# A change to a kernel

A Trainium2 kernel in raw Bass. Each change is traced through the code before it is run; then its result is given, and at the end why.

## The inputs

From the reference program:

~~~python
kernel_name = 'mk_vit_tower_cls_d1_tok_img1024_r4_9b51c9'
~~~

The reference program's inputs, by name, type and shape:

~~~text
x: float32 [16, 64, 256, 4]
cls_tok: float32 [1, 1, 256]
L0_tok_Wq_w: float32 [64, 64]
L0_tok_Wq_b: float32 [64]
L0_tok_Wk_w: float32 [64, 64]
L0_tok_Wk_b: float32 [64]
L0_tok_Wv_w: float32 [64, 64]
L0_tok_Wv_b: float32 [64]
L0_tok_w_bias: float32 [256, 256]
L0_tok_out_w: float32 [256, 256]
L0_tok_out_b: float32 [256]
L0_tok_ln_g: float32 [256]
L0_tok_ln_b: float32 [256]
L0_tok_local_mask: bool [256, 256]
L0_attn_W_in: float32 [256, 256]
L0_attn_b_in: float32 [256]
L0_attn_W_r: float32 [256, 256]
L0_attn_b_r: float32 [256]
L0_attn_W_i: float32 [256, 256]
L0_attn_b_i: float32 [256]
L0_attn_W_out: float32 [256, 256]
L0_attn_b_out: float32 [256]
L0_attn_log_a: float32 [256]
L0_ffn_Wfc_s: float32 [256, 1024]
L0_ffn_bfc_s: float32 [1024]
L0_ffn_Wproj_s: float32 [1024, 256]
L0_ffn_bproj_s: float32 [256]
L0_ffn_Wr: float32 [256, 8]
L0_ffn_Wfc: float32 [8, 256, 1024]
L0_ffn_bfc: float32 [8, 1024]
L0_ffn_Wproj: float32 [8, 1024, 256]
L0_ffn_bproj: float32 [8, 256]
~~~

## The kernel

This version passes the check below. Parts that the changes do not touch are left out, as marked.

~~~python
import concourse.bass as bass
from concourse import mybir
from contextlib import ExitStack
def vit_tower(nc, x, cls_tok, w_proj, bias_t, mask_t, out_w, ln_g, ln_b, w_in, w_r, w_i,
              w_out, b_in, b_r, b_i, b_out, log_a, w_route, fc_w, fc_b, pj_w, pj_b, out):
    F32, F32R, I32, U32, U8 = (mybir.dt.float32, mybir.dt.float32r, mybir.dt.int32,
                               mybir.dt.uint32, mybir.dt.uint8)
    ALU, ACT, AX = mybir.AluOpType, mybir.ActivationFunctionType, mybir.AxisListType
    P = 128
    NIMG, C, LH = x.shape
    H = w_proj.shape[1]
    L = LH // H
    D = C
    M = H * D
    LT, FT = L // P, M // P
    KA = C + 1
    NE = w_route.shape[1]
    HID = fc_w.shape[2]
    HT = HID // P
    BLK = L
    TOK = NIMG * L + 1
    SEQ = L + 1
    CLS_ROW = NIMG * SEQ
    TAIL_ROW = CLS_ROW + 1
    LIST_BLKS = (TOK + BLK - 1) // BLK + 1
    LIST = LIST_BLKS * BLK
    DUMP = NE * LIST
    SBLK = NIMG + 1
    MIN_BLKS = 2
    MAX_BLK = 2 * TOK // BLK + MIN_BLKS * NE
    FIRST_E, GATE_DIFF, GATE2, OUT_ROW = M, M + 1, M + 2, M + 3
    W = M + 4
    EPS = 1e-5
    BIG = 3e38
    v_rows = nc.dram_tensor("v_rows", (DUMP + 2 * P, W), F32, kind="Internal").ap()
    ctx = ExitStack()
    with ctx:
        memory = ctx
        def sb(name, shape, dt=F32):
            return memory.enter_context(nc.sbuf_tensor(name, shape, dt))
        def sem(name):
            return ctx.enter_context(nc.semaphore(name))
        def ps(name, shape):
            return ctx.enter_context(nc.psum_tensor(name, shape, F32))
        ident = sb("ident", [P, P])
        ones_pp = sb("ones_pp", [P, P])
        before = sb("before", [P, P])
# ... lines 48 to 63 left out
        W1H = [sb(f"w1h{i}", [P, FT, HID], F32R) for i in range(2)]
        W1L = [sb(f"w1l{i}", [P, FT, HID], F32R) for i in range(2)]
        W2H = [sb(f"w2h{i}", [P, HT, M], F32R) for i in range(2)]
        W2L = [sb(f"w2l{i}", [P, HT, M], F32R) for i in range(2)]
# ... lines 68 to 70 left out
        G_SLOTS = 4
        g_act = sb("g_act", [P, G_SLOTS, BLK])
        GH = sb("GH", [P, HT, BLK], F32R)
        GL = sb("GL", [P, HT, BLK], F32R)
        XH = [sb(f"xh{i}", [P, FT, BLK], F32R) for i in range(2)]
        XL = [sb(f"xl{i}", [P, FT, BLK], F32R) for i in range(2)]
        yb = sb("yb", [P, 2, M])
        run = sb("run", [P, NE])
# ... lines 79 to 96 left out
        ends_i = sb("ends_i", [P, NE], I32)
# ... lines 98 to 102 left out
        CXH = sb("CXH", [P, FT, 2], F32R)
        CXL = sb("CXL", [P, FT, 2], F32R)
        c_h1 = sb("c_h1", [1, M])
        c_y = sb("c_y", [1, M])
# ... lines 107 to 127 left out
        X = [sb(f"x{i}", [KA, LH]) for i in range(2)]
        E = sb("E", [P, LT, 2 * M])
        tanh_q = sb("tanh_q", [P, LT, M])
        XR = [sb(f"xr{i}", [P, LT, M]) for i in range(2)]
        rden = sb("rden", [P, LT, M])
        Y = sb("Y", [P, LT, M])
        YT = sb("YT", [P, FT, L])
        H0 = [sb(f"h0_{i}", [P, LT, M]) for i in range(2)]
        H1 = [sb(f"h1_{i}", [P, LT, M]) for i in range(2)]
        U = sb("U", [P, LT, M])
        V = [sb(f"v{i}", [P, LT, W]) for i in range(2)]
        UTH = sb("UTH", [P, FT, L], F32R)
        UTL = sb("UTL", [P, FT, L], F32R)
        TR = sb("TR", [P, FT, L])
        TI = sb("TI", [P, FT, L])
        A = sb("A", [P, FT, L])
        S = sb("S", [P, FT, L])
        HS = sb("HS", [P, FT, L])
# ... lines 146 to 165 left out
        CV = sb("CV", [P, W])
# ... lines 167 to 169 left out
        R = sb("R", [P, 2, W])
        info = sb("info", [P, 2, 4])
# ... lines 172 to 179 left out
        ps_t = ps("ps_t", [P, FT, L])
# ... lines 181 to 186 left out
        fc_loop = [ps_proj[:, 0, :], ps_proj[:, 2, :]]
        y_loop = [ps_nd[:, 0, 0:M], ps_nd[:, 1, 0:M]]
# ... lines 189 to 194 left out
        ones_in_x, base_stored = sem("ones_in_x"), sem("base_stored")
# ... lines 196 to 220 left out
        expert_done = sem("expert_done")
        bounds_ready, ends_ready, where_ready = sem("bounds_ready"), sem("ends_ready"), sem("where_ready")
        count_dve, tails_stored = sem("count_dve"), sem("tails_stored")
        rows_loaded, info_read, pt_ready, xh_ready, xl_ready = (
            sem("rows_loaded"), sem("info_read"), sem("pt_ready"), sem("xh_ready"), sem("xl_ready"))
        fc_ready, gelu_done, gh_done, gl_done = (sem("fc_ready"), sem("gelu_done"), sem("gh_done"),
                                                 sem("gl_done"))
        y_ps, y_done, yt_done, sum_done = sem("y_ps"), sem("y_done"), sem("yt_done"), sem("sum_done")
        info_done, added = sem("info_done"), sem("added")
        cls_base, cls_out = sem("cls_base"), sem("cls_out")
        lnb_loaded, lines, route_w = sem("lnb_loaded"), sem("lines"), sem("route_w")
        lg_copied, lg_done, mask_done, dif_done = (sem("lg_copied"), sem("lg_done"),
                                                   sem("mask_done"), sem("dif_done"))
        seconds_stored = sem("seconds_stored")
        run_ready, sel_done = sem("run_ready"), sem("sel_done")
        carried, hx_done = sem("carried"), sem("hx_done")
        cls_row1, cls_s = sem("cls_row1"), sem("cls_s")
        DEPTH = 5
        PEEL = DEPTH + DEPTH % 2
        def steps(step):
            def over(eng):
                for t in range(PEEL):
                    step(t, t % 2)
                with eng.Fori(PEEL // 2, NIMG // 2) as pair:
                    step(pair * 2, 0)
                    step(pair * 2 + 1, 1)
                for t in range(NIMG, NIMG + DEPTH - 1):
                    step(t, t % 2)
            return over
        def live(n):
            return not isinstance(n, int) or 0 <= n < NIMG
        def after(eng, semaphore, value):
            if not isinstance(value, int) or value > 0:
                eng.wait_ge(semaphore, value)
        def at_most(value, limit):
            return min(value, limit) if isinstance(value, int) else value
        CONSTS = 14
        CLS_MASK, CLS_ROUTE, ROUTE = 16, 28, 16
        def dve_wait(dve, semaphore, value, use="dve"):
            dve.wait_ge(semaphore, value)
            if not isinstance(value, int):
                dve.memset(carrier[use][:], 0.0)
        def pool_wait(pool, semaphore, value, use="pool"):
            pool.wait_ge(semaphore, value)
            if not isinstance(value, int):
                half = minus_half[0:1, 0:1]
                return pool.tensor_tensor(carrier[use][:], half, half, ALU.add)
        def flat(buf):
            return buf[:].rearrange("p a b -> p (a b)")
        def over_lt(a):
            return a[:].unsqueeze(1).to_broadcast([P, LT, a.shape[1]])
        def over_e(a):
            return a.unsqueeze(2).to_broadcast([P, LT, NE])
        W_LOADS = 5
        GATE_W = (w_r, w_i, w_in)
        halves = ((0, 0), (1, 0), (0, 1))
        def store_base(sp, n):
            sp.wait_ge(sum_done, n + 1)
            dst = out[bass.ds(n * SEQ + 1, L), :].rearrange("(a p) m -> p a m", p=P)
            sp.dma_start(dst, yb[:]).then_inc(base_stored, 16)
        def mixer_sync(sp):
            def load_x(n, par):
                after(sp, proj_ready, LT * (n - 1))
                sp.dma_start(X[par][0:C, :], x[n]).then_inc(x_loaded[par], 16)
# ... lines 285 to 310 left out
            def step(t, par):
                if live(t) and not (isinstance(t, int) and t < 2):
                    load_x(t, par)
                if live(t - 5):
                    store_base(sp, t - 5)
            return step
        def experts_sync(sp):
            def rows(b):
                return v_rows[bass.ds(b * BLK, BLK), :].rearrange("(p a) m -> p a m", a=2)
            def load_rows(b, source):
                after(sp, pt_ready, b)
                after(sp, info_read, b)
                sp.dma_start(R[:], rows(source)).then_inc(rows_loaded, 16)
            store_base(sp, NIMG - 1)
            sp.wait_ge(ends_ready, 1)
            for e in range(NE):
                end = sp.value_load(ends_i[0:1, e:e + 1], min_val=e * LIST, max_val=e * LIST + TOK)
                sp.dma_start(v_rows[bass.ds(end, BLK), :].rearrange("(p a) m -> p a m", a=2),
                             tail_rows[:]).then_inc(tails_stored, 16)
            sp.wait_ge(tails_stored, 16 * NE)
            sp.wait_ge(cls_scattered, 32)
            for i in range(2):
                sp.wait_ge(scattered[i], 16 * 2 * LT * (NIMG // 2))
            load_rows(0, 0)
            sp.wait_ge(cls_base, 1)
            sp.dma_start(out[CLS_ROW:CLS_ROW + 1, :], c_y[:]).then_inc(base_stored, 16)
            sp.wait_ge(where_ready, 1)
            end = sp.value_load(bounds[0:1, NE:NE + 1], min_val=MIN_BLKS * NE,
                                max_val=MAX_BLK)
            with sp.Fori(1, end) as b:
                source = sp.value_load(where_i[0:1, bass.ds(b, 1)], min_val=0,
                                       max_val=NE * LIST_BLKS - 1)
                load_rows(b, source)
            sp.wait_ge(pt_ready, end)
            sp.wait_ge(info_read, end)
            sp.dma_start(R[:], rows(0)).then_inc(rows_loaded, 16)
            sp.wait_ge(added, end * 32 + 32)
            sp.wait_ge(rows_loaded, end * 16 + 16)
            sp.dma_start(c_y[:], out[CLS_ROW:CLS_ROW + 1, :]).then_inc(cls_out, 16)
            sp.wait_ge(cls_out, 16)
            first_rows = out[0:NIMG * SEQ, :].rearrange("(n s) m -> n s m", s=SEQ)[:, 0, :]
            sp.dma_start(first_rows.rearrange("(a n) m -> a n m", a=1),
                         c_y[:].unsqueeze(1).to_broadcast([1, NIMG, M])).then_inc(cls_out, 16)
            sp.wait_ge(cls_out, 32)
            sp.wait_ge(base_stored, 16 * (NIMG + 1))
        def expert_of(w, g):
            if isinstance(g, int):
                return w[g]
            return w[bass.ds(g, 1)].rearrange("a c n -> (a c) n")
        def fc_of(g):
            return expert_of(fc_w, g).rearrange("(k p) n -> p k n", p=P)
        def pj_of(g):
            return expert_of(pj_w, g).rearrange("(j p) m -> p j m", p=P)
        def load_stage(pool, g):
            if not isinstance(g, int) or g > 0:
                pool_wait(pool, w_split, g, "stage")
            pool.dma_start(stage1[:], fc_of(g)).then_inc(staged, 16)
            pool.dma_start(stage2[:], pj_of(g)).then_inc(staged, 16)
        def load_high(pool, g, i):
            if not isinstance(g, int) or g > 1:
                pool_wait(pool, expert_done, g - 1, "set")
            pool.dma_start(W1H[i][:], fc_of(g)).then_inc(high_loaded, 16)
            pool.dma_start(W2H[i][:], pj_of(g)).then_inc(high_loaded, 16)
            pool.dma_start(fcb[i][:], expert_of(fc_b, g)).then_inc(biases_loaded[i], 16)
            pool.dma_start(pjb[i][:], expert_of(pj_b, g).to_broadcast([P, M])
                           ).then_inc(biases_loaded[i], 16)
        PARTS = 4
        def split_low(pool, g, i, part=None):
            if part in (None, 0):
                pool.wait_ge(staged, g * 32 + 32)
                pool.wait_ge(high_loaded, g * 32 + 32)
            for q in range(PARTS) if part is None else (part,):
                stage, high, low = ((stage1, W1H, W1L), (stage2, W2H, W2L))[q * 2 // PARTS]
                n = 2 * FT * HID // PARTS
                cols = slice((q % (PARTS // 2)) * n, (q % (PARTS // 2) + 1) * n)
                last = pool.tensor_tensor(flat(low[i])[:, cols], flat(stage)[:, cols],
                                          flat(high[i])[:, cols].bitcast(F32), ALU.subtract)
            if part in (None, PARTS - 1):
                last.then_inc(w_split, 1)
        def inv_std(pool, i, n):
            pool.wait_ge(mv_done[i], LT * (n + 1))
            pool.tensor_tensor(ve[i][:], mv[i][:, :, 1], eps[:], ALU.add).then_inc(ve_done[i], 1)
            pool.wait_ge(ve_done[i], n + 1)
            after(pool, [hn_done, u_ready, v_ready][i], LT * n)
            pool.tensor_tensor(rstd[i][:], ve[i][:], minus_half[:], ALU.pow
                               ).then_inc(rstd_done[i], 1)
        def scatter(pool, source, where_to, semaphore):
            pool.indirect_dma_start(out=v_rows, out_offset=bass.IndirectOffsetOnAxis(
                ap=where_to, axis=0), in_=source, in_offset=None).then_inc(semaphore, 16)
        def mixer_pool(pool):
# ... lines 401 to 424 left out
            def cls_inv_std(i, count):
                pool.wait_ge(cls_dve, count)
                pool.tensor_tensor(c_ve[i][:, 0:1], c_mv[i][:, 1:2], eps[0:1, 0:1], ALU.add
                                   ).then_inc(cls_pool, 1)
                pool.wait_ge(cls_pool, 2 * i + 1)
                pool.tensor_tensor(c_rs[i][:, 0:1], c_ve[i][:, 0:1], minus_half[0:1, 0:1], ALU.pow
                                   ).then_inc(cls_pool, 1)
# ... lines 432 to 436 left out
            for i in range(3):
                pool.tensor_tensor(gates_l[i][:], gates_raw[i], gates_h[i][:].bitcast(F32),
                                   ALU.subtract).then_inc(gate_w_split, 1)
            def step(t, par):
                if live(t - 3):
                    inv_std(pool, 2, t - 3)
                if live(t - 1):
# ... lines 444 to 446 left out
                    if isinstance(n, int) and n == 0:
                        pool.wait_ge(w_loaded, 16 * W_LOADS)
                        pool.wait_ge(lnb_loaded, 16)
                    for i, (bc, semaphore, done) in enumerate((
                            (lng_bc, (hn_done, LT * (n + 1)), hg_done),
                            (lnb_bc, (hg_done, n + 1), h0_done))):
# ... lines 453 to 480 left out
        def experts_pool(pool):
            load_stage(pool, 2)
            def add_rows(b):
                pool.wait_ge(carried, b * 2 + 1)
                pool_wait(pool, added, b * 32 + 32).then_inc(carried, 1)
                pool.wait_ge(carried, b * 2 + 2)
                pool_wait(pool, y_done, b * 2 + (2 * SBLK + 2), "y").then_inc(carried, 1)
                for a in range(2):
                    pool.indirect_dma_start(
                        out=out, out_offset=bass.IndirectOffsetOnAxis(ap=rows_to[:, a:a + 1],
                                                                      axis=0),
                        in_=yb[:, a, :], in_offset=None, compute_op=ALU.add).then_inc(added, 16)
            def expert(g, i, first, end, prefetch):
                if prefetch:
                    load_high(pool, g + 1, 1 - i)
                add_rows(first)
                if prefetch:
                    split_low(pool, g + 1, 1 - i)
                if prefetch == 2:
                    load_stage(pool, g + 2)
                with pool.Fori(first + 1, end) as b:
                    add_rows(b)
            def limits(g):
                first = pool.value_load(bounds[0:1, bass.ds(g - 1, 1)], min_val=0,
                                        max_val=MAX_BLK - MIN_BLKS)
                end = pool.value_load(bounds[0:1, bass.ds(g, 1)], min_val=MIN_BLKS,
                                      max_val=MAX_BLK)
                return first, end
            pool.wait_ge(bounds_ready, 1)
            pool.wait_ge(base_stored, 16 * (NIMG + 1))
            pool.tensor_tensor(carrier["start"][:], minus_half[0:1, 0:1], minus_half[0:1, 0:1],
                               ALU.add).then_inc(carried, 1)
            with pool.Fori(0, NE // 2 - 1) as pair:
                for i in (1, 0):
                    g = pair * 2 + (2 - i)
                    expert(g, i, *limits(g), 2)
            expert(NE - 1, 1, *limits(NE - 1), 1)
            expert(NE, 0, *limits(NE), 0)
        def split_product(pe, dst, w, cols, x, width=None):
            parts = [(a, b, k) for a, b in halves for k in range(FT)]
            for q, (a, b, k) in enumerate(parts):
                rhs = x[b][:, k, :] if width is None else x[b][:, k, 0:width]
                last = pe.matmul(dst, w[a][:, k, cols], rhs, start=(q == 0),
                                 stop=(q == len(parts) - 1))
            return last
        def fc(pe, b, i, j, xs, banks):
            if j >= len(banks):
                pe.wait_ge(gelu_done, b * HT + (j - len(banks) + 1))
            split_product(pe, banks[j % len(banks)], (W1H[i], W1L[i]), slice(j * P, (j + 1) * P), xs
                          ).then_inc(fc_ready, 1)
        def project_hidden(pe, b, i, j, banks):
            pe.wait_ge(gl_done, b * HT + (j + 1))
            for a in range(2):
                for q, (g, w) in enumerate(((GH, W2H), (GH, W2L), (GL, W2H))):
                    last = pe.matmul(banks[a], g[:, j, a * P:(a + 1) * P], w[i][:, j, :],
                                     start=(j == 0 and q == 0), stop=(j == HT - 1 and q == 2))
                if j == HT - 1:
                    last.then_inc(y_ps, 1)
        LAG = 3
        def mixer_tensor(pe):
            def columns(row, dst):
                for k in range(FT):
                    for c in range(2):
                        last = pe.matmul(dst[:, 2 * k + c:2 * k + c + 1],
                                         row[0:1, k * P:(k + 1) * P], ones_pp[0:1, 0:1],
                                         start=True, stop=True)
                return last
            def cls_a():
                pe.wait_ge(consts, CONSTS)
                pe.wait_ge(cls_dve, 3)
                columns(c_u, ps_ip[:, 0, :]).then_inc(cls_pe, 1)
                pe.wait_ge(gate_w_split, 6)
                pe.wait_ge(cls_dve, 4)
                for i in range(3):
                    for e in range(FT):
                        dst = ps_ri[:, i // 2, ((i % 2) * FT + e) * 2:((i % 2) * FT + e) * 2 + 2]
                        last = split_product(pe, dst, (gates_h[i], gates_l[i]),
                                             slice(e * P, (e + 1) * P), (c_uh, c_ul))
                last.then_inc(cls_pe, 1)
            def cls_b():
                pe.wait_ge(cls_dve, 7)
                pe.wait_ge(hx_done, 1)
                for k in range(FT):
                    last = pe.matmul(ps_h[0:1, 0, :], c_h[:, k:k + 1], wout_sb[:, k, :],
                                     start=(k == 0), stop=(k == FT - 1))
                last.then_inc(cls_pe, 1)
            def cls_c():
                pe.wait_ge(cls_dve, 10)
                pe.wait_ge(b_done, FT)
                columns(CV, ps_ip[:, 0, :]).then_inc(cls_pe, 1)
                pe.wait_ge(cls_dve, 11)
                pe.wait_ge(prep, 8)
                pe.wait_ge(tanh_done, FT)
                for q, (b, k) in enumerate([(b, k) for b in range(2) for k in range(FT)]):
                    last = pe.matmul(ps_lg[0:2, 0, :], (CXH, CXL)[b][:, k, :], route_hl[:, k, :],
                                     start=(q == 0), stop=(q == 2 * FT - 1))
                last.then_inc(cls_pe, 1)
            def cls_d():
                pe.wait_ge(route_dve, CLS_MASK)
                pe.wait_ge(tanh_done, 2 * FT)
                pe.matmul(ps_tot, ones_r[:], rmask[:, 0, :], start=True, stop=True
                          ).then_inc(cls_pe, 1)
            def head_view(par, lt, h):
                return X[par].rearrange("c (l h) -> c l h", h=H)[:, lt * P:(lt + 1) * P, h]
            def project(n, par, lt):
                pe.wait_ge(x_loaded[par], 8 * (n - par) + 16)
                after(pe, ekv_done, LT * n + lt)
                if lt == 0 and live(n - 5):
                    pe.wait_ge(gelu_done, HT * (n - 4))
                for h in range(H):
                    last = pe.matmul(ps_proj[:, h, :], head_view(par, lt, h), wproj[:, h, :],
                                     start=True, stop=True)
                last.then_inc(proj_ready, 1)
            def transposes(src):
                for lt in range(LT):
                    for f in range(FT):
                        last = pe.transpose(ps_t[:, f, lt * P:(lt + 1) * P],
                                            src[:, lt, f * P:(f + 1) * P], ident[:])
                return last
            def gate_pair(n, e):
                if e == 0:
                    pe.wait_ge(ul_done, n + 1)
                    if live(n - 2):
                        pe.wait_ge(run_ready, n)
                    elif n == 0:
                        pe.wait_ge(cls_dve, 7)
# ... lines 607 to 614 left out
            def input_gate(n, e):
                if e == 0:
                    after(pe, b_done, FT * n)
                    if isinstance(n, int) and n == 1:
                        pe.wait_ge(cls_dve, 11)
                split_product(pe, ps_ip[:, e, :], (gates_h[2], gates_l[2]),
                              slice(e * P, (e + 1) * P), (UTH, UTL)).then_inc(ip_ready, 1)
            def transpose_v(n, t, par):
                pe.wait_ge(v_ready, LT * (n + 1))
                pe.wait_ge(yT_sb, at_most(n + 3, NIMG))
                if isinstance(t, int) and t > NIMG:
                    pe.wait_ge(ul_done, NIMG)
                    pe.wait_ge(vl_done, n)
                transposes(V[1 - par]).then_inc(vT_ps, 1)
            def transpose_u(n):
                pe.wait_ge(u_ready, LT * (n + 1))
                after(pe, vl_done, n - 1)
                transposes(U).then_inc(uT_ps, 1)
            def ranks(n):
                pe.wait_ge(mask_done, n + 1)
                for lt in range(LT):
                    for k in range(lt + 1):
                        pe.matmul(ps_rank[:, lt, :], (before_r if k == lt else ones_r)[:],
                                  rmask[:, k, :], start=(k == 0), stop=(k == lt))
                for k in range(LT):
                    last = pe.matmul(ps_tot, ones_r[:], rmask[:, k, :], start=(k == 0),
                                     stop=(k == LT - 1))
                last.then_inc(rank_ready, 1)
            pe.wait_ge(proj_loaded, 16)
            pe.wait_ge(ones_in_x, 2)
            def step(t, par):
# ... lines 646 to 654 left out
                if live(t - 4):
                    n = t - 4
                    pe.wait_ge(vl_done, n + 1)
                    pe.wait_ge(run_ready, n + 1)
                    pe.wait_ge(tanh_done, at_most(FT * (n + 2), FT * NIMG))
                    for lt in range(LT):
                        for q, (b, k) in enumerate([(b, k) for b in range(2) for k in range(FT)]):
# ... lines 662 to 666 left out
                if live(t - 3):
                    n = t - 3
                    pe.wait_ge(scan_done, FT * (n + 1))
                    pe.wait_ge(hx_done, at_most(n + 2, NIMG))
                    for lt in range(LT):
                        for k in range(FT):
# ... lines 673 to 704 left out
                for j in range(HT + LAG):
                    if j < HT and live(n):
                        if j == 0 and isinstance(n, int) and n == 0:
                            pe.wait_ge(w_split, 1)
                        if j == 0 and not live(t):
                            pe.wait_ge(gelu_done, HT * n)
                        fc(pe, n, 0, j, (XH[par], XL[par]), fc_loop)
                    if j == 1 and live(n):
# ... lines 713 to 732 left out
                        transpose_u(t - 1)
                if isinstance(t, int) and t == 1:
                    cls_b()
                if isinstance(t, int) and t == 2:
                    cls_c()
                if isinstance(t, int) and t == 3:
                    cls_d()
            return step
        def experts_tensor(pe):
            b = NIMG
            for j in range(HT):
                if j >= len(fc_loop):
                    pe.wait_ge(gelu_done, b * HT + (j - len(fc_loop) + 1))
                split_product(pe, fc_loop[j % 2][:, 0:2], (W1H[0], W1L[0]),
                              slice(j * P, (j + 1) * P), (CXH, CXL)).then_inc(fc_ready, 1)
            pe.wait_ge(gl_done, b * HT + HT)
            pe.wait_ge(y_done, 2 * b)
            for j in range(HT):
                for q, (g, w) in enumerate(((GH, W2H), (GH, W2L), (GL, W2H))):
                    last = pe.matmul(y_loop[0][0:2, :], g[:, j, 0:2], w[0][:, j, :],
                                     start=(j == 0 and q == 0), stop=(j == HT - 1 and q == 2))
            last.then_inc(y_ps, 2)
            def transpose_rows(b):
                pe.wait_ge(rows_loaded, b * 16 + 16)
                after(pe, xl_ready, b)
                for a in range(2):
                    for f in range(FT):
                        last = pe.transpose(ps_t[:, f, a * P:(a + 1) * P],
                                            R[:, a, f * P:(f + 1) * P], ident[:])
                last.then_inc(pt_ready, 1)
            def block(b, i, g):
                pe.wait_ge(w_split, g + 1)
                pe.wait_ge(xl_ready, b + 1)
                for j in range(HT):
                    fc(pe, b + SBLK, i, j, (XH[0], XL[0]), fc_after)
                    if j >= LAG:
                        if j == LAG:
                            pe.wait_ge(y_done, b * 2 + 2 * SBLK)
                        project_hidden(pe, b + SBLK, i, j - LAG, y_loop)
                transpose_rows(b + 1)
                for j in range(HT - LAG, HT):
                    project_hidden(pe, b + SBLK, i, j, y_loop)
            pe.wait_ge(vl_done, NIMG)
            transpose_rows(0)
            pe.wait_ge(b_done, FT * NIMG)
            experts(pe, block)
        def experts(eng, block, start=None, finish=None):
            eng.wait_ge(bounds_ready, 1)
            with eng.Fori(0, NE // 2) as pair:
                for i in (1, 0):
                    g = pair * 2 + (2 - i)
                    first = eng.value_load(bounds[0:1, bass.ds(g - 1, 1)], min_val=0,
                                           max_val=MAX_BLK - MIN_BLKS)
                    end = eng.value_load(bounds[0:1, bass.ds(g, 1)], min_val=MIN_BLKS,
                                         max_val=MAX_BLK)
                    if start:
                        start(g, i, pair + (1 - i))
                    with eng.Fori(first, end) as b:
                        block(b, i, g)
                    if finish:
                        finish(g, i)
        def gelu(act, b, i, j, banks, width=BLK):
            act.wait_ge(fc_ready, b * HT + (j + 1))
            if j >= G_SLOTS:
                act.wait_ge(gl_done, b * HT + (j - G_SLOTS + 1))
            act.activation(g_act[:, j % G_SLOTS, 0:width], banks[j % len(banks)][:, 0:width],
                           ACT.Gelu_apprx_tanh, bias=fcb[i][:, j:j + 1]).then_inc(gelu_done, 1)
        def mixer_scalar(act):
            def exp_and_tanh(n, par, lt):
                act.wait_ge(proj_ready, LT * n + lt + 1)
                after(act, nd_ready, LT * n)
                act.activation(E[:, lt, M:2 * M].rearrange("p (h d) -> p h d", h=H),
                               ps_proj[:, :, D:2 * D], ACT.Exp).then_inc(exp_done, 1)
                after(act, t1_done, LT * n)
                act.activation(tanh_q[:, lt, :].rearrange("p (h d) -> p h d", h=H),
                               ps_proj[:, :, 0:D], ACT.Tanh, scale=0.5)
                after(act, hx_done, n - 1)
                act.copy(XR[par][:, lt, :].rearrange("p (h d) -> p h d", h=H),
                         ps_proj[:, :, 3 * D:4 * D]).then_inc(tq_done, 1)
            def cls_a():
                act.wait_ge(cls_pe, 1)
                act.copy(c_uh[:].rearrange("p k c -> p (k c)"), ps_ip[:, 0, 0:2 * FT]
                         ).then_inc(cls_act, 1)
                act.wait_ge(cls_pe, 2)
                act.wait_ge(prep, 3)
                for i in range(2):
                    for e in range(FT):
                        c = (i * FT + e) * 2
                        last = act.activation(c_g[:, i, e:e + 1], ps_ri[:, 0, c:c + 1],
                                              ACT.Tanh, bias=bhalf[:, i, e:e + 1], scale=0.5)
                last.then_inc(cls_act, 1)
            def tanh_route(n):
                act.wait_ge(dif_done, n + 2)
                act.activation(rtanh[:], rdif[:], ACT.Tanh, scale=0.5).then_inc(route_act, 1)
            def high_g(n, j):
                act.wait_ge(gelu_done, n * HT + (j + 1))
                act.copy(GH[:, j, :], g_act[:, j % G_SLOTS, :]).then_inc(gh_done, 1)
            def tanh_gates(n, e):
                act.wait_ge(ri_ready, FT * n + e + 1)
                after(act, s_done, n)
                if isinstance(n, int) and n == 0:
                    act.wait_ge(gate_w_split, 6)
                act.activation(TR[:, e, :], ps_ri[:, 0, :], ACT.Tanh, bias=bhalf[:, 0, e:e + 1],
                               scale=0.5)
                act.activation(TI[:, e, :], ps_ri[:, 1, :], ACT.Tanh, bias=bhalf[:, 1, e:e + 1],
                               scale=0.5).then_inc(tanh_done, 1)
            def step(t, par):
                if live(t):
                    exp_and_tanh(t, par, 0)
                if live(t - 1):
                    act.wait_ge(yT_ps, t)
                    act.copy(YT[:], ps_t[:]).then_inc(yT_sb, 1)
                if isinstance(t, int) and t == 0:
                    act.wait_ge(prep, 2)
# ... lines 847 to 860 left out
                for j in range(HT + 1):
# ... lines 862 to 872 left out
                    if live(t - 3) and j == 6:
                        act.wait_ge(vT_ps, t - 2)
                        after(act, fc_ready, HT * (t - 4))
                        act.copy(XH[1 - par][:], ps_t[:]).then_inc(vh_done, 1)
                    if isinstance(t, int) and t == 1 and j == 6:
                        cls_a()
                    if live(t - 1) and j == 7:
                        act.wait_ge(uT_ps, t)
                        after(act, ip_ready, FT * (t - 1))
                        act.copy(UTH[:], ps_t[:]).then_inc(uh_done, 1)
                if isinstance(t, int) and t == 2:
                    act.wait_ge(cls_pe, 4)
# ... lines 885 to 888 left out
        def experts_scalar(act):
            for j in range(HT):
                gelu(act, NIMG, 0, j, fc_loop, 2)
            def high_x(b):
                act.wait_ge(pt_ready, b + 1)
                act.copy(XH[0][:], ps_t[:]).then_inc(xh_ready, 1)
            def start(g, i, nth):
                act.wait_ge(biases_loaded[i], nth * 32 + 32)
            def block(b, i, g):
                for j in range(HT):
                    gelu(act, b + SBLK, i, j, fc_after)
                high_x(b + 1)
            high_x(0)
            experts(act, block, start)
        def low_g(dve, b, j, width=BLK):
            dve.wait_ge(gh_done, b * HT + (j + 1))
            dve.tensor_tensor(GL[:, j, 0:width], g_act[:, j % G_SLOTS, 0:width],
                              GH[:, j, 0:width].bitcast(F32), ALU.subtract).then_inc(gl_done, 1)
        def mixer_vector(dve):
            def routed(n, instruction, k):
                instruction.then_inc(route_dve, 1)
                dve.wait_ge(route_dve, ROUTE * n + (CLS_ROUTE + k))
            def stats(i, srcs, n):
                for lt, src in enumerate(srcs):
                    dve.bn_stats(st[i][:, lt, :], src).then_inc(raw[i], 1)
                dve_wait(dve, raw[i], LT * (n + 1))
                for lt in range(LT):
                    dve.bn_aggr(mv[i][:, lt, :], st[i][:, lt, :]).then_inc(mv_done[i], 1)
            def norm(i, dst, src, lt):
                return dve.tensor_scalar(dst, src, mv[i][:, lt, 0:1], rstd[i][:, lt:lt + 1],
                                         ALU.subtract, ALU.mult)
# ... lines 920 to 978 left out
            def cls_low():
                dve.wait_ge(cls_act, 1)
                dve.tensor_tensor(c_ul[:].rearrange("p k c -> p (k c)"), ps_ip[:, 0, 0:2 * FT],
                                  c_uh[:].rearrange("p k c -> p (k c)").bitcast(F32), ALU.subtract
                                  ).then_inc(cls_dve, 1)
# ... lines 984 to 999 left out
            def cls_b():
                dve.wait_ge(cls_pe, 3)
                dve.tensor_tensor(c_h1[:], c_row[:], ps_h[0:1, 0, :], ALU.add).then_inc(cls_row1, 1)
                dve.wait_ge(cls_row1, 1)
                dve.tensor_tensor(c_h1[:], c_h1[:], bout_bc[0:1, :], ALU.add).then_inc(cls_row1, 1)
                dve.wait_ge(cls_row1, 2)
                dve.bn_stats(c_st[1][:], c_h1[:]).then_inc(cls_dve, 1)
                dve.wait_ge(cls_dve, 8)
                dve.bn_aggr(c_mv[1][:], c_st[1][:]).then_inc(cls_dve, 1)
                dve.wait_ge(cls_pool, 4)
                dve.tensor_scalar(CV[0:1, 0:M], c_h1[:], c_mv[1][:, 0:1], c_rs[1][:, 0:1],
                                  ALU.subtract, ALU.mult).then_inc(cls_dve, 1)
            def cls_c():
                count = [0]
                def chain(instruction):
                    count[0] += 1
                    instruction.then_inc(route_dve, 1)
                    dve.wait_ge(route_dve, count[0])
# ... lines 1018 to 1049 left out
            def cls_d():
                dve.wait_ge(cls_pe, 6)
                dve.tensor_tensor(run[:], list_f[:], ps_tot, ALU.add).then_inc(run_ready, 1)
            def ekv(n, lt):
                dve.wait_ge(tq_done, LT * n + lt + 1)
                dve.tensor_tensor(E[:, lt, 0:M].rearrange("p (h d) -> p h d", h=H),
                                  ps_proj[:, :, 2 * D:3 * D],
                                  E[:, lt, M:2 * M].rearrange("p (h d) -> p h d", h=H), ALU.mult
                                  ).then_inc(ekv_done, 1)
            def numerator(n, tt):
                dve.wait_ge(nd_ready, LT * n + tt + 1)
                dve.reciprocal(rden[:, tt, :], ps_nd[:, tt, M:2 * M]).then_inc(recip_done, 1)
                if tt == 0:
                    after(dve, yT_ps, n)
                dve.scalar_tensor_tensor(Y[:, tt, :], tanh_q[:, tt, :], 1.0, ps_nd[:, tt, 0:M],
                                         ALU.add, ALU.mult).then_inc(t1_done, 1)
            def shared(n, js):
                if live(n):
                    for j in js:
                        low_g(dve, n, j)
            def step(t, par):
# ... lines 1071 to 1076 left out
                    def chain(instruction):
                        k[0] += 1
                        routed(n, instruction, k[0])
# ... lines 1080 to 1123 left out
                if live(t - 4):
                    n = t - 4
                    v = V[par]
                    dve.wait_ge(route_act, n + 2)
                    chain(dve.tensor_copy(v[:, :, FIRST_E], ridx[:, 0, :]))
                    dve.tensor_scalar(v[:, :, GATE_DIFF], rtanh[:], -1.0, None, ALU.mult)
                    chain(dve.tensor_scalar(v[:, :, GATE2], rtanh[:], 0.5, 0.5, ALU.mult, ALU.add))
                    dve.wait_ge(rank_ready, n + 1)
                    chain(dve.tensor_tensor(rpos[:], ps_rank, over_lt(run), ALU.add))
                    dve.tensor_tensor(run[:], run[:], ps_tot, ALU.add).then_inc(run_ready, 1)
                shared(t - 4, range(0, 1))
                if live(t):
                    numerator(t, 1)
                    dve.wait_ge(t1_done, LT * (t + 1))
                    dve.wait_ge(recip_done, LT * (t + 1))
                    dve.scalar_tensor_tensor(Y[:], Y[:], 0.5, rden[:], ALU.mult, ALU.mult
                                             ).then_inc(y_ready, 1)
                if isinstance(t, int) and t == 1:
                    cls_low()
                shared(t - 4, range(1, 2))
# ... lines 1144 to 1188 left out
                if live(t - 3):
                    n = t - 3
                    dve.wait_ge(vh_done, n + 1)
                    dve.tensor_tensor(XL[1 - par][:], ps_t[:], XH[1 - par][:].bitcast(F32),
                                      ALU.subtract).then_inc(vl_done, 1)
                if live(t - 2):
                    n = t - 2
# ... lines 1196 to 1215 left out
                if live(t - 4):
                    n = t - 4
                    for a in range(2):
                        dve.wait_ge(y_ps, 2 * n + a + 1)
                        if a == 0:
                            after(dve, base_stored, 16 * n)
                        dve.tensor_tensor(yb[:, a, :], y_loop[a], pjb[0][:], ALU.add
                                          ).then_inc(y_done, 1)
                    dve.wait_ge(y_done, 2 * (n + 1))
                    dve.tensor_tensor(yb[:], yb[:], H1[par][:], ALU.add).then_inc(sum_done, 1)
                if isinstance(t, int) and t == 0:
# ... lines 1227 to 1234 left out
                    dve.wait_ge(biases_loaded[0], 32)
            return step
        def experts_vector(dve):
            count = [0]
            def chain(instruction):
                count[0] += 1
                instruction.then_inc(count_dve, 1)
                dve.wait_ge(count_dve, count[0])
            dve.wait_ge(run_ready, NIMG + 1)
            dve.tensor_copy(ends_i[:], run[:]).then_inc(ends_ready, 1)
            chain(dve.tensor_tensor(cnt["size"][:], run[:], list_f[:], ALU.subtract))
            chain(dve.tensor_scalar(cnt_i[:], cnt["size"][:], float(BLK - 1), None, ALU.add))
            chain(dve.tensor_scalar(cnt_s[:], cnt_i[:], BLK.bit_length() - 1, None,
                                    ALU.arith_shift_right))
            chain(dve.tensor_copy(cnt["n"][:], cnt_s[:]))
            chain(dve.tensor_scalar(cnt["blocks"][:], cnt["n"][:], float(MIN_BLKS), None, ALU.max))
            chain(dve.tensor_tensor_scan(cnt["end"][:], ones_pp[:, 0:NE], cnt["blocks"][:],
                                         0.0, ALU.mult, ALU.add))
            dve.memset(bounds[:, 0:1], 0)
            dve.tensor_copy(bounds[:, 1:NE + 1], cnt["end"][:]).then_inc(bounds_ready, 1)
            dve.tensor_scalar(cnt["skip"][:], cnt["blocks"][:], -1.0, float(LIST_BLKS),
                              ALU.mult, ALU.add)
            dve.tensor_copy(hop[:, NE - 1, :], block_f[:])
            chain(dve.memset(carrier["count"][:], 0.0))
            for e in range(NE - 1):
                last = dve.tensor_scalar(hop[:, e, :], block_f[:], cnt["end"][:, e:e + 1],
                                         cnt["skip"][:, e:e + 1], ALU.is_ge, ALU.mult)
            chain(last)
            chain(dve.tensor_reduce(where[:], hop[:].rearrange("p e b -> p b e"), AX.X, ALU.add))
            dve.tensor_copy(where_i[:], where[:]).then_inc(where_ready, 1)
            b = NIMG
            for j in range(HT):
                dve.wait_ge(gelu_done, b * HT + (j + 1))
                dve.tensor_copy(GH[:, j, 0:2], g_act[:, j % G_SLOTS, 0:2]).then_inc(gh_done, 1)
                low_g(dve, b, j, 2)
            dve.wait_ge(y_ps, 2 * b + 2)
            for a in range(2):
                cols = slice(a * P, (a + 1) * P)
                dve.tensor_tensor(c_y[:, cols], y_loop[0][0:1, cols], pjb[0][0:1, cols], ALU.add
                                  ).then_inc(y_done, 1)
            dve.wait_ge(y_done, 2 * b + 2)
            dve.tensor_tensor(c_y[:], c_y[:], c_h1[:], ALU.add).then_inc(cls_base, 1)
            dve.memset(carrier["end"][:], 0.0).then_inc(expert_done, 1)
            dve.wait_ge(base_stored, 16 * NIMG)
            def next_info(b):
                dve.wait_ge(rows_loaded, b * 16 + 16)
                dve.tensor_copy(info[:], R[:, :, M:W]).then_inc(info_read, 1)
            def next_x(b):
                dve.wait_ge(xh_ready, b + 1)
                dve.tensor_tensor(XL[0][:], ps_t[:], XH[0][:].bitcast(F32), ALU.subtract
                                  ).then_inc(xl_ready, 1)
            def start(g, i, nth):
                dve_wait(dve, biases_loaded[i], nth * 32 + 32)
                dve_wait(dve, expert_done, g, "end")
            def block(b, i, g):
                for j in range(HT):
                    dve.wait_ge(gelu_done, (b + SBLK) * HT + (j + 1))
                    dve.tensor_copy(GH[:, j, :], g_act[:, j % G_SLOTS, :]).then_inc(gh_done, 1)
                    if j:
                        low_g(dve, b + SBLK, j - 1)
                    if j == 4:
                        dve.wait_ge(info_read, b + 1)
                        dve.tensor_scalar(info_t[:], info[:, :, 0], number[i][:], None,
                                          ALU.is_equal).then_inc(info_done, 1)
# ... lines 1299 to 1308 left out
                dve.wait_ge(added, b * 32 + 32)
                dve.tensor_copy(rows_to[:], info[:, :, 3]).then_inc(info_done, 1)
                dve.wait_ge(info_done, b * 4 + 4)
                next_info(b + 1)
                for a in range(2):
                    dve.wait_ge(y_ps, b * 2 + (2 * SBLK + a + 1))
                    dve.tensor_tensor(yt[:, a, :], y_loop[a], pjb[i][:], ALU.add
                                      ).then_inc(yt_done, 1)
                dve.wait_ge(yt_done, b * 2 + 2)
                for a in range(2):
                    dve.tensor_scalar(yb[:, a, :], yt[:, a, :], gate[:, a:a + 1], None, ALU.mult
                                      ).then_inc(y_done, 1)
            def finish(g, i):
                dve.tensor_scalar(number[i][:], number[i][:], 2.0, None, ALU.add
                                  ).then_inc(expert_done, 1)
            next_info(0)
            next_x(0)
            experts(dve, block, start, finish)
        block = ctx.enter_context(nc.Block())
        @block.sync
        def _(sp):
            steps(mixer_sync(sp))(sp)
            experts_sync(sp)
        @block.gpsimd
        def _(pool):
            steps(mixer_pool(pool))(pool)
            experts_pool(pool)
        @block.scalar
        def _(act):
            steps(mixer_scalar(act))(act)
            experts_scalar(act)
        @block.vector
        def _(dve):
            steps(mixer_vector(dve))(dve)
            experts_vector(dve)
        @block.tensor
        def _(pe):
            steps(mixer_tensor(pe))(pe)
            experts_tensor(pe)
def kernel(**inputs):
# ... lines 1349 to 1381 left out
    for name, a in list(arrays.items()):
        arrays[name] = a = np.ascontiguousarray(a)
        args.append(nc.dram_tensor(name, a.shape, my.dt.from_np(a.dtype), kind="ExternalInput").ap())
    rows = nimg * (length + 1)
    out = nc.dram_tensor("out", (rows + 1 + 256, m), my.dt.float32, kind="ExternalOutput").ap()
# ... lines 1387 to 1390 left out
~~~

## The check

Each version is built for the chip and then run in the instruction-level simulator with its race detector on. The run must end, and the outputs must be finite and agree with the reference within bounds. A version can fail by a data race, a semaphore race, a deadlock, NaN or inf, wrong values, a read of memory that it has not written, or a refusal by the build. The simulator fills memory that was never written with NaN and refuses most reads of bytes that still belong to an earlier tile.

## Change 1, to the kernel above

~~~diff
--- before.py
+++ after.py
@@ -227,7 +227,7 @@
                                                  sem("gl_done"))
         y_ps, y_done, yt_done, sum_done = sem("y_ps"), sem("y_done"), sem("yt_done"), sem("sum_done")
         info_done, added = sem("info_done"), sem("added")
-        cls_base, cls_out = sem("cls_base"), sem("cls_out")
+        cls_base, cls_stored, cls_out = sem("cls_base"), sem("cls_stored"), sem("cls_out")
         lnb_loaded, lines, route_w = sem("lnb_loaded"), sem("lines"), sem("route_w")
         lg_copied, lg_done, mask_done, dif_done = (sem("lg_copied"), sem("lg_done"),
                                                    sem("mask_done"), sem("dif_done"))
@@ -321,7 +321,6 @@
                 after(sp, pt_ready, b)
                 after(sp, info_read, b)
                 sp.dma_start(R[:], rows(source)).then_inc(rows_loaded, 16)
-            store_base(sp, NIMG - 1)
             sp.wait_ge(ends_ready, 1)
             for e in range(NE):
                 end = sp.value_load(ends_i[0:1, e:e + 1], min_val=e * LIST, max_val=e * LIST + TOK)
@@ -332,8 +331,9 @@
             for i in range(2):
                 sp.wait_ge(scattered[i], 16 * 2 * LT * (NIMG // 2))
             load_rows(0, 0)
+            store_base(sp, NIMG - 1)
             sp.wait_ge(cls_base, 1)
-            sp.dma_start(out[CLS_ROW:CLS_ROW + 1, :], c_y[:]).then_inc(base_stored, 16)
+            sp.dma_start(out[CLS_ROW:CLS_ROW + 1, :], c_y[:]).then_inc(cls_stored, 16)
             sp.wait_ge(where_ready, 1)
             end = sp.value_load(bounds[0:1, NE:NE + 1], min_val=MIN_BLKS * NE,
                                 max_val=MAX_BLK)
@@ -352,7 +352,7 @@
             sp.dma_start(first_rows.rearrange("(a n) m -> a n m", a=1),
                          c_y[:].unsqueeze(1).to_broadcast([1, NIMG, M])).then_inc(cls_out, 16)
             sp.wait_ge(cls_out, 32)
-            sp.wait_ge(base_stored, 16 * (NIMG + 1))
+            sp.wait_ge(base_stored, 16 * NIMG)
         def expert_of(w, g):
             if isinstance(g, int):
                 return w[g]
@@ -507,7 +507,8 @@
                                       max_val=MAX_BLK)
                 return first, end
             pool.wait_ge(bounds_ready, 1)
-            pool.wait_ge(base_stored, 16 * (NIMG + 1))
+            pool.wait_ge(cls_stored, 16)
+            pool.wait_ge(base_stored, 16 * NIMG)
             pool.tensor_tensor(carrier["start"][:], minus_half[0:1, 0:1], minus_half[0:1, 0:1],
                                ALU.add).then_inc(carried, 1)
             with pool.Fori(0, NE // 2 - 1) as pair:
@@ -739,19 +740,6 @@
                     cls_d()
             return step
         def experts_tensor(pe):
-            b = NIMG
-            for j in range(HT):
-                if j >= len(fc_loop):
-                    pe.wait_ge(gelu_done, b * HT + (j - len(fc_loop) + 1))
-                split_product(pe, fc_loop[j % 2][:, 0:2], (W1H[0], W1L[0]),
-                              slice(j * P, (j + 1) * P), (CXH, CXL)).then_inc(fc_ready, 1)
-            pe.wait_ge(gl_done, b * HT + HT)
-            pe.wait_ge(y_done, 2 * b)
-            for j in range(HT):
-                for q, (g, w) in enumerate(((GH, W2H), (GH, W2L), (GL, W2H))):
-                    last = pe.matmul(y_loop[0][0:2, :], g[:, j, 0:2], w[0][:, j, :],
-                                     start=(j == 0 and q == 0), stop=(j == HT - 1 and q == 2))
-            last.then_inc(y_ps, 2)
             def transpose_rows(b):
                 pe.wait_ge(rows_loaded, b * 16 + 16)
                 after(pe, xl_ready, b)
@@ -772,8 +760,21 @@
                 transpose_rows(b + 1)
                 for j in range(HT - LAG, HT):
                     project_hidden(pe, b + SBLK, i, j, y_loop)
+            b = NIMG
+            for j in range(HT):
+                if j >= len(fc_loop):
+                    pe.wait_ge(gelu_done, b * HT + (j - len(fc_loop) + 1))
+                split_product(pe, fc_loop[j % 2][:, 0:2], (W1H[0], W1L[0]),
+                              slice(j * P, (j + 1) * P), (CXH, CXL)).then_inc(fc_ready, 1)
             pe.wait_ge(vl_done, NIMG)
             transpose_rows(0)
+            pe.wait_ge(gl_done, b * HT + HT)
+            pe.wait_ge(y_done, 2 * b)
+            for j in range(HT):
+                for q, (g, w) in enumerate(((GH, W2H), (GH, W2L), (GL, W2H))):
+                    last = pe.matmul(y_loop[0][0:2, :], g[:, j, 0:2], w[0][:, j, :],
+                                     start=(j == 0 and q == 0), stop=(j == HT - 1 and q == 2))
+            last.then_inc(y_ps, 2)
             pe.wait_ge(b_done, FT * NIMG)
             experts(pe, block)
         def experts(eng, block, start=None, finish=None):
@@ -1131,6 +1132,9 @@
                     dve.wait_ge(rank_ready, n + 1)
                     chain(dve.tensor_tensor(rpos[:], ps_rank, over_lt(run), ALU.add))
                     dve.tensor_tensor(run[:], run[:], ps_tot, ALU.add).then_inc(run_ready, 1)
+                    if isinstance(n, int) and n == NIMG - 1:
+                        dve.wait_ge(run_ready, NIMG + 1)
+                        dve.tensor_copy(ends_i[:], run[:]).then_inc(ends_ready, 1)
                 shared(t - 4, range(0, 1))
                 if live(t):
                     numerator(t, 1)
@@ -1241,7 +1245,6 @@
                 instruction.then_inc(count_dve, 1)
                 dve.wait_ge(count_dve, count[0])
             dve.wait_ge(run_ready, NIMG + 1)
-            dve.tensor_copy(ends_i[:], run[:]).then_inc(ends_ready, 1)
             chain(dve.tensor_tensor(cnt["size"][:], run[:], list_f[:], ALU.subtract))
             chain(dve.tensor_scalar(cnt_i[:], cnt["size"][:], float(BLK - 1), None, ALU.add))
             chain(dve.tensor_scalar(cnt_s[:], cnt_i[:], BLK.bit_length() - 1, None,
@@ -1262,11 +1265,20 @@
             chain(last)
             chain(dve.tensor_reduce(where[:], hop[:].rearrange("p e b -> p b e"), AX.X, ALU.add))
             dve.tensor_copy(where_i[:], where[:]).then_inc(where_ready, 1)
+            def next_info(b):
+                dve.wait_ge(rows_loaded, b * 16 + 16)
+                dve.tensor_copy(info[:], R[:, :, M:W]).then_inc(info_read, 1)
+            def next_x(b):
+                dve.wait_ge(xh_ready, b + 1)
+                dve.tensor_tensor(XL[0][:], ps_t[:], XH[0][:].bitcast(F32), ALU.subtract
+                                  ).then_inc(xl_ready, 1)
             b = NIMG
             for j in range(HT):
                 dve.wait_ge(gelu_done, b * HT + (j + 1))
                 dve.tensor_copy(GH[:, j, 0:2], g_act[:, j % G_SLOTS, 0:2]).then_inc(gh_done, 1)
                 low_g(dve, b, j, 2)
+            next_info(0)
+            next_x(0)
             dve.wait_ge(y_ps, 2 * b + 2)
             for a in range(2):
                 cols = slice(a * P, (a + 1) * P)
@@ -1276,13 +1288,6 @@
             dve.tensor_tensor(c_y[:], c_y[:], c_h1[:], ALU.add).then_inc(cls_base, 1)
             dve.memset(carrier["end"][:], 0.0).then_inc(expert_done, 1)
             dve.wait_ge(base_stored, 16 * NIMG)
-            def next_info(b):
-                dve.wait_ge(rows_loaded, b * 16 + 16)
-                dve.tensor_copy(info[:], R[:, :, M:W]).then_inc(info_read, 1)
-            def next_x(b):
-                dve.wait_ge(xh_ready, b + 1)
-                dve.tensor_tensor(XL[0][:], ps_t[:], XH[0][:].bitcast(F32), ALU.subtract
-                                  ).then_inc(xl_ready, 1)
             def start(g, i, nth):
                 dve_wait(dve, biases_loaded[i], nth * 32 + 32)
                 dve_wait(dve, expert_done, g, "end")
@@ -1321,8 +1326,6 @@
             def finish(g, i):
                 dve.tensor_scalar(number[i][:], number[i][:], 2.0, None, ALU.add
                                   ).then_inc(expert_done, 1)
-            next_info(0)
-            next_x(0)
             experts(dve, block, start, finish)
         block = ctx.enter_context(nc.Block())
         @block.sync
~~~

### Trace

1. The diff in order.
   - New semaphore `cls_stored`.
   - SP: `store_base(sp, NIMG - 1)` moves from before the tails to after `load_rows(0, 0)` (`yb`, `out`, `sum_done`, `base_stored`).
   - SP: the class row store now increments `cls_stored`, and the final wait becomes `16 * NIMG`.
   - Pool: one wait becomes two, `cls_stored` 16 and `base_stored` 16*NIMG.
   - PE: `transpose_rows(0)` moves between the class-token fc and its projection (`ps_t`, `R`, `rows_loaded`, `pt_ready`).
   - DVE: the `ends_i` copy moves into the mixer step for n = NIMG-1.
   - DVE: `next_info(0)` and `next_x(0)` move before the class-token output (`info`, `XL[0]`, `info_read`, `xl_ready`).

2. `base_stored`, all trips. `store_base(n)` waits `sum_done` n+1. DVE waits `base_stored` 16n before it writes `yb` for n. So store n is issued only after stores 0..n-1 reached 16n. The last store raises the count from 16(NIMG-1) to 16*NIMG, and nothing printed increments it further. The waits at 16*NIMG on DVE, Pool and SP therefore each mean all base rows have landed. The Trainium skill's DMA page says a semaphore shared by two DMAs in flight can reach a value through mixed increments; the class row no longer shares this one, so that mixture cannot occur. `cls_stored` receives a single DMA of 16 and has one waiter, at 16.

3. Is the class row store still ordered with its later users? Pool waits `cls_stored` 16 before `carrier["start"]` and every `add_rows`. SP rereads `out[CLS_ROW]` into `c_y` only after `added` reaches end*32+32, which includes Pool's last DMAs, issued after that wait. This orders both the DRAM row and the overwrite of `c_y`. The other 32 of `added` comes from lines left out; its target is unchanged. Dropping the class row from SP's final wait leaves no gap.

4. `yb` with the later store. The final mixer sum writes `yb`, and the store reads it after `sum_done` NIMG. The next `yb` writer is DVE's `block(0, ...)`, past `dve.wait_ge(base_stored, 16 * NIMG)`. The Pool adds into the same `out` rows follow its own wait. Both uses remain closed.

5. `ends_i`. NIMG = 1024. The Python tail of `steps` runs t = 1024..1027, so at t = 1027, n = 1023 is an int and the branch is emitted once. `run_ready` has one increment from `cls_d` and 1024 from images, total 1025 = NIMG+1. The copy waits for that value after the last `run` add, so the same-engine read after write has its semaphore. The value copied is the one copied before. Nothing printed changes `run` later. SP waits `ends_ready` 1 before any `value_load`.

6. What did SP lose by starting tails without `sum_done` NIMG? It could have ordered tail writes against scatters. Printed code waits `scattered` only after the tails, and DVE's last sum does not visibly wait for the last Pool scatter. On addresses, each tail starts at `end` of its list, while scattered positions come from ranks plus the running base and stay below `end`. `LIST` has a spare block, so end+BLK stays inside the list. Disjointness comes from values, not from `sum_done`. The initial write of `tail_rows` and the scatter calls lie in omitted lines, so their ordering is not fully visible. `ends_ready` is itself raised by a DVE instruction in the last mixer step, so any setup DVE had waited for by then is covered.

7. `load_rows(0, 0)` reads `v_rows` after `tails_stored` 16*NE, `cls_scattered` 32, and both `scattered[i]` at 16*2*LT*512, the full counts. `R` has no printed earlier user. `load_rows(1)` needs `pt_ready` 1 and `info_read` 1, so `rows_loaded` 16 can only come from load 0. The middle load b likewise needs count b of both readers; the last load waits for `end`.

8. PE's `ps_t`. Before `transpose_rows(0)`, `vl_done` NIMG says DVE finished the last V readout, which itself follows ACT's `vh_done`. `transpose_v` at t > NIMG also required `ul_done` NIMG. Thus the old readers are gone. ACT's `high_x(0)` waits `pt_ready` 1 and DVE's `next_x(0)` waits `xh_ready` 1, so ACT and DVE never read this bank together. `transpose_rows(1)` requires `xl_ready` 1.

9. `XH[0]` and `XL[0]` are rewritten while class-token work continues. Could PE still need them? The class token fc uses `CXH`/`CXL`; mixer image NIMG-2 used slot 0, earlier on PE. The skill's TensorE page says matmuls start and complete in program order, so `pt_ready` from the transposes proves those reads ended. The projection now after the transposes reads `GH`, `GL`, `W2H[0]` and `W2L[0]` only.

10. `GH`, `g_act` and the y bank. The class projection waits `gl_done` b*HT+HT and `y_done` 2b as before. Block 0's fc follows it on PE, so ACT's first four `g_act` slots are rewritten after those `gl_done` counts. DVE's first `GH` write in block 0 follows `y_ps` 2*NIMG+2. PE's first y write in block 0 waits `y_done` 2*SBLK = 2*NIMG+2. Early `xl_ready` gives PE no route past its class projection.

11. Is there a deadlock? DVE at `next_info(0)` needs `rows_loaded`; SP gives it after `ends_ready` (already issued), tails and scatters, before it waits for `sum_done` or `cls_base`. DVE at `next_x(0)` needs ACT, which finishes the eight-style j loop of class gelus; these need PE fc and DVE `gl_done`, both ahead. ACT then needs PE's transposes, which need only `vl_done`, `rows_loaded` and the earlier fc. PE next needs `gl_done`, already issued by DVE. DVE then gets `y_ps`, raises `cls_base`, and SP stores the row; Pool proceeds. DVE's wait for `base_stored` is served by the store SP placed before its `cls_base` wait. The chain is acyclic. Pool's omitted mixer part must finish its scatters; no printed edge makes it depend on the class output.

12. Definitions and operands: `next_info` and `next_x` are now defined before their first calls, and the inner `b` parameter shadows `b = NIMG`. In PE's function `transpose_rows` takes its own `b`; `b = NIMG` is set before the loops. No operand changed form. One semaphore is added; the total cannot be formed from printed lines.

13. Weighing: every moved read retains an ordering line. The riskiest new access is the early `transpose_rows(0)` with the following `XH[0]`/`XL[0]` rewrite, closed by `pe.wait_ge(vl_done, NIMG)` and the `pt_ready`, `xh_ready`, `xl_ready` chain. Residual doubt sits in tail stores against omitted scatters. The forecast is a pass.

Verdict before the run: it passes the check (chance of passing: 84 in 100).

### Result

The version passed the check.

## Why change 1 passed

A near version failed with a semaphore race:

~~~text
SemaphoreRace: SP (I-274) increments semaphore 112:base_stored from 256 to 272 and is not ordered after DVE (I-3429)'s wait for it >= 256, which can be met by SP (I-272) (incremented it to 256) and also by this update: on hardware the wait may pass after either.
~~~

From that version to this one:

~~~diff
--- before.py
+++ after.py
@@ -228,5 +228,5 @@
         y_ps, y_done, yt_done, sum_done = sem("y_ps"), sem("y_done"), sem("yt_done"), sem("sum_done")
         info_done, added = sem("info_done"), sem("added")
-        cls_base, cls_out = sem("cls_base"), sem("cls_out")
+        cls_base, cls_stored, cls_out = sem("cls_base"), sem("cls_stored"), sem("cls_out")
         lnb_loaded, lines, route_w = sem("lnb_loaded"), sem("lines"), sem("route_w")
         lg_copied, lg_done, mask_done, dif_done = (sem("lg_copied"), sem("lg_done"),
@@ -334,5 +334,5 @@
             store_base(sp, NIMG - 1)
             sp.wait_ge(cls_base, 1)
-            sp.dma_start(out[CLS_ROW:CLS_ROW + 1, :], c_y[:]).then_inc(base_stored, 16)
+            sp.dma_start(out[CLS_ROW:CLS_ROW + 1, :], c_y[:]).then_inc(cls_stored, 16)
             sp.wait_ge(where_ready, 1)
             end = sp.value_load(bounds[0:1, NE:NE + 1], min_val=MIN_BLKS * NE,
@@ -353,5 +353,5 @@
                          c_y[:].unsqueeze(1).to_broadcast([1, NIMG, M])).then_inc(cls_out, 16)
             sp.wait_ge(cls_out, 32)
-            sp.wait_ge(base_stored, 16 * (NIMG + 1))
+            sp.wait_ge(base_stored, 16 * NIMG)
         def expert_of(w, g):
             if isinstance(g, int):
@@ -508,5 +508,6 @@
                 return first, end
             pool.wait_ge(bounds_ready, 1)
-            pool.wait_ge(base_stored, 16 * (NIMG + 1))
+            pool.wait_ge(cls_stored, 16)
+            pool.wait_ge(base_stored, 16 * NIMG)
             pool.tensor_tensor(carrier["start"][:], minus_half[0:1, 0:1], minus_half[0:1, 0:1],
                                ALU.add).then_inc(carried, 1)
~~~

The tightest place is `base_stored`. `store_base(sp, NIMG - 1)` now stands directly before `sp.wait_ge(cls_base, 1)` and the class-row store. DVE raises `cls_base` and then runs `dve.wait_ge(base_stored, 16 * NIMG)`, which protects `yb`.

In the near version the class-row store also incremented `base_stored`. The message gives DVE's wait for 256 two possible suppliers: I-272, which reached 256, and I-274, which went to 272. From the code these are the last base store and the class-row store. The rule behind the message: a wait must not be one that can also be met by a later increment ordered neither after the wait nor after the increments the wait counted. The Trainium skill's DMA page warns of the same for two DMAs in flight on one semaphore, since early engine completions of the later one can fill the count.

Here the class store ends in `.then_inc(cls_stored, 16)`. Nothing lifts `base_stored` above 256, and each final wait on it needs every base store. Pool keeps both conditions through `pool.wait_ge(cls_stored, 16)` and `pool.wait_ge(base_stored, 16 * NIMG)`.

The original kernel also shared `base_stored`, with the last base store issued before the tails and their waits. That earlier placement is the likely reason it passed the checker.

On a chip. No chip run of this version is shown, and a pass in the simulator leaves that open.

The trace in hindsight. The forecast was right. Step 2 decided it: the class row no longer shares `base_stored`, so the mixture cannot occur.

Step 5 is false in "NIMG = 1024": the message's 256 and 272 match 16 * NIMG and 16 * (NIMG + 1), so NIMG is 16. Its "t = 1024..1027" should be 16..19, "n = 1023" should be 15, and "total 1025" should be 17. Step 7's "16*2*LT*512" should have 8 as its last factor. The ordering arguments survive these corrections.

Step 11's "eight-style j loop" was a guess at HT. Steps 3, 6 and 11 leaned partly on left-out lines. The pass settles the doubt over tails and scatters for the simulator only.

To carry over. When a DMA store is moved next to another that increments the same semaphore, check every wait for the lower count: if the later DMA's increment is ordered neither after that wait nor after the increments it counts, it can help meet it.
